# A change to a kernel

A Trainium2 kernel in raw Bass. Each change is traced through the code before it is run; then its result is given, and at the end why.

## The inputs

From the reference program:

~~~python
kernel_name = 'mk_decoder_postln_d1_seqx_r4_83a4ff'
~~~

The reference program's inputs, by name, type and shape:

~~~text
x: float32 [32, 256, 256]
ctx_1024: float32 [32, 120, 256]
L0_attn_basis: float32 [256, 256]
L0_attn_q_coeffs: float32 [64, 256]
L0_attn_k_coeffs: float32 [64, 256]
L0_attn_v_coeffs: float32 [64, 256]
L0_attn_o_coeffs: float32 [64, 256]
L0_attn_decay_logit: float32 []
L0_attn_out_scale: float32 []
L0_xattn_Wq: float32 [256, 256]
L0_xattn_Wk: float32 [256, 256]
L0_xattn_Wv: float32 [256, 256]
L0_xattn_Wcq: float32 [256, 256]
L0_xattn_Wck: float32 [256, 256]
L0_xattn_Wcv: float32 [256, 256]
L0_xattn_gamma: float32 [256]
L0_xattn_beta: float32 [256]
L0_xattn_W1: float32 [256, 256]
L0_xattn_b1: float32 [256]
L0_ffn_router_w: float32 [16, 256]
L0_ffn_router_b: float32 [16]
L0_ffn_w1: float32 [1024, 256]
L0_ffn_b1: float32 [1024]
L0_ffn_w2: float32 [256, 1024]
L0_ffn_b2: float32 [256]
~~~

## The kernel

This version passes the check below. Parts that the changes do not touch are left out, as marked.

~~~python
from contextlib import ExitStack
import concourse.bass as bass
from concourse import mybir
ALU = mybir.AluOpType
ACT = mybir.ActivationFunctionType
AX = mybir.AxisListType
F32 = mybir.dt.float32
F32R = mybir.dt.float32r
BF16 = mybir.dt.bfloat16
P = 128
BIG = 1e30
EPS_BLOCK = 1e-5
EPS_XATTN = 1e-3
# ... lines 14 to 22 left out
def decoder_kernel(nc, x, xT, ctxT, basisT, qcT, kcT, vcT, ocT, decay_logit, out_scale,
                   WqT, WkT, Wv, WcqT, WckT, Wcv, gamma, beta, gammaC, betaC, W1, b1, rwT, rb, w1T, fb1, w2T, fb2, out):
    NB, S, E = x.shape
    SC = ctxT.shape[2]
    KC = E // P
    TC = S // P
    CH = qcT.shape[1]
    FF = w1T.shape[1]
    FC = FF // P
    NBLK = rwT.shape[1]
    BLK = FF // NBLK
    TOPK = NBLK // 4
    assert S == 256 and E == 256 and FC == 8
    SCALE = float(E) ** -0.5
    LAG = max(lag for _, lag in ORDER)
    SENT = 4
    NE = NBLK + SENT
    ctx = ExitStack()
    with ctx:
        def sb(name, shape, dt=F32):
            return ctx.enter_context(nc.sbuf_tensor(name, shape, dt))
        def sem(name):
            return ctx.enter_context(nc.semaphore(name))
        def bank(name):
            return ctx.enter_context(nc.psum_tensor(name, [P, 512], F32))
        pA, pB, pV, pC, pD, pE = (bank(n) for n in ("pA", "pB", "pV", "pC", "pD", "pE"))
        pH = [bank("pH0"), bank("pH1")]
        ident = sb("ident", [P, P])
        ident_bf = sb("ident_bf", [P, P], BF16)
        causal_bf = sb("causal_bf", [P, P], BF16)
        dmask = sb("dmask", [P, 384])
        qkv_w = sb("qkv_w", [P, KC, 3 * CH])
        o_wT = sb("o_wT", [CH, E])
        M_hi, M_lo = sb("M_hi", [P, KC, E], F32R), sb("M_lo", [P, KC, E], F32R)
        Wv_hi, Wv_lo = sb("Wv_hi", [P, KC, E], F32R), sb("Wv_lo", [P, KC, E], F32R)
        McT = sb("McT", [P, KC, E])
        Wcv_sb = sb("Wcv_sb", [P, KC, E])
        W1_hi, W1_lo = sb("W1_hi", [P, KC, E], F32R), sb("W1_lo", [P, KC, E], F32R)
        w1_hi, w1_lo = sb("w1_hi", [P, KC, FF], F32R), sb("w1_lo", [P, KC, FF], F32R)
        w2_hi, w2_lo = sb("w2_hi", [P, FC, E], F32R), sb("w2_lo", [P, FC, E], F32R)
        rw_sb = sb("rw_sb", [P, KC, NBLK])
        rb_row = sb("rb_row", [P, TC, NBLK])
        g_row, be_row = sb("g_row", [P, TC, E]), sb("be_row", [P, TC, E])
        b1_row, b2_row = sb("b1_row", [P, TC, E]), sb("b2_row", [P, TC, E])
        g_col, be_col = sb("g_col", [P, KC]), sb("be_col", [P, KC])
# ... lines 68 to 83 stand in the diff
        qT, kT = sb("qT", [CH, S]), sb("kT", [CH, S])
        v_sb = sb("v_sb", [P, TC, CH])
        dsc = sb("dsc", [P, 384])
# ... lines 87 to 93 stand in the diff
        V = shared(2)
        pr = sb("pr", [P, 384])
        prT = sb("prT", [P, 384])
        nmax, ssum, rsum = sb("nmax", [P, TC]), sb("ssum", [P, TC]), sb("rsum", [P, TC])
        asum = shared(3)
        z2 = shared(8)
        hg = shared(4)
        h = [sb(f"h_{i}", [P, TC, E]) for i in range(2)]
        N_sb = [sb(f"N_sb{i}", [P, KC, SC]) for i in range(2)]
        Vc = [sb(f"Vc{i}", [P, E]) for i in range(2)]
# ... lines 104 to 107 left out
        csum = shared(5)
        z3 = shared(6)
        h2g = shared(7)
        h2 = [sb(f"h2_{i}", [P, TC, E]) for i in range(2)]
        z3T_hi, z3T_lo = sb("z3T_hi", [P, KC, S], F32R), sb("z3T_lo", [P, KC, S], F32R)
        fpre = sb("fpre", [P, TC, E])
        fsum = sb("fsum", [P, TC, E])
        z4 = sb("z4", [P, TC, E])
# ... lines 116 to 122 stand in the diff
        logit = sb("logit", [P, TC, NBLK])
        lmax = sb("lmax", [P, TC])
        prob = sb("prob", [P, TC, NE])
        top8 = sb("top8", [P, TC, 8])
        top4 = sb("top4", [P, TC, 8])
        struck = sb("struck", [P, TC, NE])
        nmask = sb("nmask", [P, TC, NBLK], BF16)
# ... lines 130 to 153 stand in the diff
        s_hhi = [sem(f"s_hid_hi{f}") for f in range(4)]
        s_hlo = [sem(f"s_hid_lo{f}") for f in range(4)]
        s_stat = {k: sem(f"s_stat{k}") for k in LN}
        s_mv = {k: sem(f"s_mv{k}") for k in LN}
        s_ve = {k: sem(f"s_ve{k}") for k in LN}
        s_rstd = {k: sem(f"s_rstd{k}") for k in LN}
        s_ln = {k: sem(f"s_ln{k}") for k in LN}
        def after(eng, which, n):
            if not isinstance(n, int) or n > 0:
                eng.wait_ge(which, n)
        def after_apart(eng, which, n, own):
            if not isinstance(n, int):
                n = eng.snap(n)
                eng.wait_ge(own, 1)
            after(eng, which, n)
        def loads(b, par):
            return 8 * (b - par) + 16
        def run(eng, steps, tail=None):
# ... lines 172 to 181 left out
            with eng.Fori(first, NB - 1, 2) as i:
                turn(i, 0)
# ... lines 184 to 227 stand in the diff
                after(sp, s["qkv_mm"], b - 1)
                sp.dma_start(xT_sb[par][:, :, :], xT[b].rearrange("(k p) t -> p k t", p=P)).then_inc(s_xT[par], 16)
                after(sp, s["ctx_mm"], b - 1)
                sp.dma_start(ctx_sb[par][:, :, :], ctxT[b].rearrange("(k p) t -> p k t", p=P)).then_inc(s_ctx[par], 16)
# ... lines 232 to 240 stand in the diff
                    store(j, (par + lag + 1) % 2)
            first = LAG + 2 + LAG % 2
# ... lines 243 to 246 left out
                turn(i + 1, 1)
            for i in range(NB, NB + lag + 1):
# ... lines 249 to 300 stand in the diff
                after(pool, s_ve[k], b + 1)
                pool.tensor_tensor(rstd[k][:, :], ve[k][:, :], half[:, :], ALU.pow).then_inc(s_rstd[k], 1)
            def affine(z, zg, out_t, s_g, s_b, b):
                pool.tensor_tensor(zg[:, :, :], z[:, :, :], g_row[:, :, :], ALU.mult).then_inc(s_g, 1)
                after(pool, s_g, b + 1)
                pool.tensor_tensor(out_t[:, :, :], zg[:, :, :], be_row[:, :, :], ALU.add).then_inc(s_b, 1)
# ... lines 307 to 314 left out
            def cpv(b, par):
                norm_scale(3, b, eps_xattn)
            def ln3(b, par):
# ... lines 318 to 324 stand in the diff
            def w1(b, par):
                norm_scale(4, b, eps_xattn)
# ... lines 327 to 335 left out
                pool.tensor_tensor(x2b[par][:, :, :], x2[:, :, :], b2_row[:, :, :], ALU.add).then_inc(s["x2b"], 1)
# ... lines 337 to 340 left out
        def _(pe):
            def product(out_ap, terms):
                for n, (lhs, rhs) in enumerate(terms):
                    mm = pe.matmul(out_ap, lhs, rhs, start=(n == 0), stop=(n == len(terms) - 1))
                return mm
            def split(lhs_hi, lhs_lo, rhs_hi, rhs_lo):
# ... lines 347 to 372 stand in the diff
                for c in range(TC):
                    mm = product(pA[:, S + CH * c:S + CH * c + CH],
                                 [(xT_sb[par][:, k, cols(c)], qkv_w[:, k, 2 * CH:3 * CH]) for k in range(KC)])
                mm.then_inc(s["qkv_mm"], 1)
            def sc(b, par):
                after(pe, s["v"], b + 1)
                product(pA[:, 0:256], [(kT[:, P:S], qT[:, :])])
                product(pA[:, 256:384], [(kT[:, 0:P], qT[:, 0:P])]).then_inc(s["sc_mm"], 1)
            def ret_(b, par):
                after(pe, s["dsc"], b + 1)
                pe.matmul(pA[0:CH, 0:S], v_sb[:, 1, :], dsc[:, 0:256], start=True, stop=False)
# ... lines 384 to 394 stand in the diff
                    product(pV[:, SC * c:SC * c + SC],
                            [(McT[:, k, cols(c)], ctx_sb[par][:, k, :]) for k in range(KC)])
                product(pV[0:SC, 256:512], [(ctx_sb[par][:, k, :], Wcv_sb[:, k, :]) for k in range(KC)])\
                    .then_inc(s["ctx_mm"], 1)
            def turned(bank_ap, src):
                for k in range(KC):
                    for c in range(TC):
# ... lines 402 to 411 stand in the diff
                    for k in range(KC):
                        terms += split(M_hi[:, k, cols(c)], M_lo[:, k, cols(c)], x1T_hi[:, k, :], x1T_lo[:, k, :])
# ... lines 414 to 419 stand in the diff
                    terms = []
                    for k in range(KC):
                        terms += split(x1T_hi[:, k, cols(c)], x1T_lo[:, k, cols(c)], Wv_hi[:, k, :], Wv_lo[:, k, :])
                    mm = product(pV[:, cols(c, E)], terms)
                mm.then_inc(s["v_mm"], 1)
            def s_(b, par):
# ... lines 426 to 431 left out
                pe.matmul(pB[:, 256:384], ident_bf[:, :], causal_bf[:, :], start=False, stop=True)\
                    .then_inc(s["s_mm"], 1)
            def pt(b, par):
                after(pe, s["ssum"], b + 1)
                for c in range(3):
                    mm = pe.transpose(pB[:, cols(c)], pr[:, cols(c)], ident[:, :])
                mm.then_inc(s["pt_mm"], 1)
            def pv(b, par):
                after(pe, s["prT"], b + 1)
                after(pe, s["V"], b + 1)
# ... lines 442 to 453 stand in the diff
                mm.then_inc(s["cs_mm"], 1)
            def cpt(b, par):
                after(pe, s["csm"], b + 1)
                for c in range(TC):
                    mm = pe.transpose(pC[0:SC, cols(c)], prc[:, c, :], ident[:, :])
                mm.then_inc(s["cpt_mm"], 1)
            def cpv(b, par):
                after(pe, s["prcT"], b + 1)
                after(pe, s["Vc"], b + 1)
                for c in range(TC):
# ... lines 464 to 473 stand in the diff
                    for k in range(KC):
                        terms += split(z3T_hi[:, k, cols(c)], z3T_lo[:, k, cols(c)], W1_hi[:, k, :], W1_lo[:, k, :])
# ... lines 476 to 485 stand in the diff
                                 [(x2T[:, k, cols(c)], rw_sb[:, k, :]) for k in range(KC)])
                mm.then_inc(s["lg_mm"], 1)
            def mt(b, par):
                after(pe, s["nmask"], b + 1)
                for c in range(TC):
                    mm = pe.transpose(pE[0:NBLK, cols(c, 64)].bitcast(BF16), nmask[:, c, :], ident_bf[:, :])
# ... lines 492 to 497 stand in the diff
                        after(pe, s["ysum"], b)
                    elif f == 1:
# ... lines 500 to 502 left out
                    for n in range(2):
# ... lines 504 to 508 left out
                        mm = product(pH[f % 2][:, cols(n, S)], terms)
                    mm.then_inc(s_hmm[f], 1)
# ... lines 511 to 516 stand in the diff
                        terms += split(hid_hi[:, k, cols(c)], hid_lo[:, k, cols(c)], w2_hi[:, k, :], w2_lo[:, k, :])
                    for n, (lhs, rhs) in enumerate(terms):
                        if n == 18 and c == 0:
                            after(pe, s_hlo[3], b + 1)
                        mm = pe.matmul(pH[0][:, cols(c, E)], lhs, rhs, start=(n == 0), stop=(n == len(terms) - 1))
                    if c == TC - 1:
                        mm.then_inc(s["y_mm"], 1)
# ... lines 524 to 526 left out
                         h0=hidden(0), h1=hidden(1), h2=hidden(2), h3=hidden(3), y0=output(0), y1=output(1)))
        def flat(t):
# ... lines 529 to 563 stand in the diff
                after(act, s["x1Tl"], b + 1)
                act.activation(flat(x1T), pB[:, :], ACT.Copy).then_inc(s["x1T"], 1)
# ... lines 566 to 592 left out
                copy(prcT[0:SC, :], pC[0:SC, 0:S], s["cpt_mm"], b + 1, s["prcT"])
            def z3t(b, par):
# ... lines 595 to 601 stand in the diff
                after(act, s["struck"], b)
                for c in range(TC):
                    a = act.activation(prob[:, c, 0:NBLK], logit[:, c, :], ACT.Exp, bias=lmax[:, c:c + 1])
                a.then_inc(s["prob"], 1)
# ... lines 606 to 614 left out
                return step
            run(act, dict(qkv=qkv, ret=ret_, ctx=ctx_, x1t=x1t, g=g, v=v, s=s_, pt=pt, zt=zt, cs=cs, cpt=cpt, z3t=z3t,
# ... lines 617 to 657 stand in the diff
            def stats(k, src, s_src, b):
                after(dve, s_src, b + 1)
# ... lines 660 to 666 stand in the diff
            def normed(k, dst, src, b):
                after(dve, s_rstd[k], b + 1)
# ... lines 669 to 671 left out
                t.then_inc(s_ln[k], 1)
            def sc(b, par):
                after(dve, s["sc_mm"], b + 1)
                dve.tensor_tensor(dsc[:, :], pA[:, 0:384], dmask[:, :], ALU.mult).then_inc(s["dsc"], 1)
            def out1(b, par):
                dve.wait_ge(s_x[par], loads(b, par))
                after(dve, s["out1_mm"], b + 1)
                dve.tensor_tensor(flat(x1p), pA[:, :], flat(x_sb[par]), ALU.add).then_inc(s["x1p"], 1)
                stats(1, x1p, s["x1p"], b)
            def ln1(b, par):
# ... lines 682 to 687 stand in the diff
                after(dve, s["s_mm"], b + 1)
                dve.tensor_reduce(nmax[:, 0:1], pB[:, 256:384], AX.X, ALU.max, negate=True)
                dve.tensor_reduce(nmax[:, 1:2], pB[:, 0:256], AX.X, ALU.max, negate=True).then_inc(s["smax"], 1)
            def pv(b, par):
                after(dve, s["ssum"], b + 1)
                dve.reciprocal(rsum[:, :], ssum[:, :]).then_inc(s["rsum"], 1)
# ... lines 694 to 727 left out
                dve.tensor_tensor(flat(fpre), pD[:, :], flat(b1_row), ALU.add).then_inc(s["fpre"], 1)
# ... lines 729 to 748 left out
            def lg(b, par):
                after(dve, s["lg_mm"], b + 1)
                after(dve, s["prob"], b)
                dve.tensor_tensor(flat(logit), pE[:, 0:TC * NBLK], flat(rb_row), ALU.add).then_inc(s["logit"], 1)
# ... lines 753 to 765 stand in the diff
                after(dve, s["struck"], b + 1)
                dve.tensor_scalar(nmask[:, :, :], struck[:, :, 0:NBLK], -1.5, -BIG, ALU.is_gt, ALU.mult)\
                    .then_inc(s["nmask"], 1)
# ... lines 769 to 797 left out
    def flat(a):
        return np.ascontiguousarray(np.asarray(a).reshape(-1))
# ... lines 800 to 821 left out
~~~

## The check

Each version is built for the chip and then run in the instruction-level simulator with its race detector on. The run must end, and the outputs must be finite and agree with the reference within bounds. A version can fail by a data race, a semaphore race, a deadlock, NaN or inf, wrong values, a read of memory that it has not written, or a refusal by the build. The simulator fills memory that was never written with NaN and refuses most reads of bytes that still belong to an earlier tile.

## Change 1, to the kernel above

~~~diff
--- before.py
+++ after.py
@@ -68,16 +68,25 @@
         NX = NBLK + 3
         expand = sb("expand", [NX, FC, P], BF16)
         half, eps_block, eps_xattn = sb("half", [P, TC]), sb("eps_block", [P, TC]), sb("eps_xattn", [P, TC])
-        work = sb("work", [P, 10, 512])
+        work = sb("work", [P, 16, 512])
         def shared(n):
             return work[:, n, :].rearrange("p (a b) -> p a b", a=2)
         big1 = work[:, 0:4, :].rearrange("p n e -> p (n e)").rearrange("p (k f) -> p k f", k=KC)
+        big2 = work[:, 10:14, :].rearrange("p (n t) e -> p n t e", t=2).rearrange("p n t e -> p (n t e)")\
+            .rearrange("p (c e) -> p c e", c=FC)
         raw = {n: shared(4 + i) for i, n in enumerate("abcd")}
+        raw_v, raw_1 = shared(14), shared(15)
         basis_sb, coef = shared(8), shared(9)
         scal = sb("scal", [P, 8])
         be_wide = sb("be_wide", [P, KC, P])
         b1_parts = sb("b1_parts", [1, 3, FF], BF16)
         b1_rest = sb("b1_rest", [1, 2, FF])
+        powers = sb("powers", [P, 3])
+        power_of = sb("power_of", [P, 3])
+        decay_col = sb("decay_col", [P, 3])
+        power_step = sb("power_step", [P, 3], mybir.dt.int32)
+        mirror = sb("mirror", [P, 256])
+        power_dram = nc.dram_tensor("power_dram", (1, 3 * P), F32, kind="Internal")
         x_sb = [sb(f"x_sb{i}", [P, TC, E]) for i in range(2)]
         xT_sb = [sb(f"xT_sb{i}", [P, KC, S]) for i in range(2)]
         ctx_sb = [sb(f"ctx_sb{i}", [P, KC, SC]) for i in range(2)]
@@ -87,7 +96,7 @@
         ret = sb("ret", [CH, S])
         x1p = shared(0)
         x1 = [sb(f"x1_{i}", [P, TC, E]) for i in range(2)]
-        x1c = [sb(f"x1c_{i}", [P, TC, E]) for i in range(2)]
+        x1c = [shared(10 + i) for i in range(2)]
         x1T = sb("x1T", [P, KC, S])
         x1T_hi, x1T_lo = sb("x1T_hi", [P, KC, S], F32R), sb("x1T_lo", [P, KC, S], F32R)
         G = shared(1)
@@ -116,7 +125,7 @@
         z4g, z4b = sb("z4g", [P, TC, E]), shared(9)
         x2p = sb("x2p", [P, TC, E])
         x2 = sb("x2", [P, TC, E])
-        x2b = [sb(f"x2b_{i}", [P, TC, E]) for i in range(2)]
+        x2b = [shared(12 + i) for i in range(2)]
         x2T = sb("x2T", [P, KC, S])
         x2T_hi = [sb(f"x2T_hi{i}", [P, KC, S], F32R) for i in range(2)]
         x2T_lo = [sb(f"x2T_lo{i}", [P, KC, S], F32R) for i in range(2)]
@@ -130,24 +139,28 @@
         maskT = [sb(f"maskT{i}", [NX, S], BF16) for i in range(2)]
         hid_hi, hid_lo = sb("hid_hi", [P, FC, S], F32R), sb("hid_lo", [P, FC, S], F32R)
         ysum = sb("ysum", [P, TC, E])
-        o_sb = [sb(f"o_sb{i}", [P, TC, E]) for i in range(2)]
+        o_sb = [shared(14 + i) for i in range(2)]
         LN = range(1, 7)
         st = {k: sb(f"st{k}", [P, TC, 6]) for k in LN}
         mv = {k: sb(f"mv{k}", [P, TC, 2]) for k in LN}
         ve = {k: sb(f"ve{k}", [P, TC]) for k in LN}
         rstd = {k: sb(f"rstd{k}", [P, TC]) for k in LN}
-        s_ld, s_ld2, s_ld3 = sem("s_ld"), sem("s_ld2"), sem("s_ld3")
-        s_c = {e: sem(f"s_c_{e}") for e in ("pool", "pe", "act", "dve", "dma")}
-        s_chain = sem("s_chain")
+        loaded = {n: sem(f"loaded_{n}") for n in
+                  ("scal", "attn", "M", "Mc", "xattn", "b1", "w1", "w2", "rows")}
+        made = {n: sem(f"made_{n}") for n in
+                ("ident", "expand", "fills", "neg", "raised", "eneg", "decay", "powers", "pow_dma", "dmask",
+                 "attn_mm", "attn_w", "M_mm", "hi", "lo", "Mc_mm", "Mc",
+                 "be_wide", "be_mm", "b1_row", "ffn_hi", "ffn_lo",
+                 "bias_parts", "bias_rows")}
         s_x = [sem(f"s_x{i}") for i in range(2)]
         s_xT = [sem(f"s_xT{i}") for i in range(2)]
         s_ctx = [sem(f"s_ctx{i}") for i in range(2)]
         s_st = [sem(f"s_st{i}") for i in range(2)]
-        names = ("qkv_mm q k v sc_mm dsc ret_mm ret out1_mm x1p "
-                 "ctx_mm N Vc x1t_mm x1T x1Th x1Tl g_mm G v_mm V s_mm smax ssum pt_mm prT rsum pv_mm asum hg h "
+        names = ("qkv_mm v sc_mm dsc ret_mm ret out1_mm x1p "
+                 "ctx_mm Vc x1t_mm x1T x1Th x1Tl g_mm G v_mm V s_mm smax ssum pt_mm prT rsum pv_mm asum hg h "
                  "zt_mm hT cs_mm cmax csm cpt_mm prcT rsumc cpv_mm csum h2g h2 x1c "
                  "z3t_mm z3h z3l w1_mm fpre fsum z4g z4b x2p x2b "
-                 "x2t_mm x2T x2Th x2Tl lg_mm logit lmax prob top8 top4 struck nmask mt_mm maskT "
+                 "x2t_mm x2Th x2Tl lg_mm logit lmax prob top8 top4 struck nmask mt_mm maskT "
                  "y_mm ysum").split()
         s = {n: sem(f"s_{n}") for n in names}
         s_hmm = [sem(f"s_h_mm{f}") for f in range(4)]
@@ -184,44 +197,54 @@
                 turn(i + 1, 1)
             for i in range(NB, NB + LAG):
                 turn(i, i % 2)
-        def half_tile(t, c):
-            return t[:, c, :]
+        def ready(eng, b, *what):
+            if isinstance(b, int) and b == 0:
+                for name, n in what:
+                    eng.wait_ge(made[name], n)
         block = ctx.enter_context(nc.Block())
         @block.sync
         def _(sp):
             def rows(w):
                 return w.rearrange("(k p) n -> p k n", p=P)
-            def fetch(dst, src, landed=s_ld):
-                sp.dma_start(dst, src).then_inc(landed, 16)
-            fetch(basis_sb[:, :, :], rows(basisT))
-            for n, w in enumerate((qcT, kcT, vcT, ocT)):
-                fetch(coef[:, :, n * CH:(n + 1) * CH], rows(w))
-            fetch(scal[:, 0:1], decay_logit.partition_broadcast(P))
-            fetch(scal[:, 1:2], out_scale.partition_broadcast(P))
-            for n, w in zip("abcd", (WqT, WkT, WcqT, WckT)):
-                fetch(raw[n][:, :, :], rows(w))
-            fetch(g_col[:, :], gammaC)
-            fetch(be_col[:, :], betaC)
-            for t in range(TC):
-                fetch(g_row[:, t, :], gamma.partition_broadcast(P))
-                fetch(be_row[:, t, :], beta.partition_broadcast(P))
-                fetch(b1_row[:, t, :], b1.partition_broadcast(P))
-                fetch(b2_row[:, t, :], fb2.partition_broadcast(P))
-                fetch(rb_row[:, t, :], rb.partition_broadcast(P))
-            fetch(Wcv_sb[:, :, :], rows(Wcv))
-            fetch(rw_sb[:, :, :], rows(rwT))
-            fetch(b1_rest[:, 0, :], fb1.rearrange("(o n) -> o n", o=1))
-            fetch(big1[:, :, :], rows(w1T))
-            sp.wait_ge(s_c["pe"], 3)
-            fetch(raw["a"][:, :, :], rows(Wv), s_ld2)
-            fetch(raw["b"][:, :, :], rows(W1), s_ld2)
-            sp.wait_ge(s_c["dve"], 2)
-            fetch(big1[:, :, :].rearrange("p k (c n) -> p (k c) n", n=E), rows(w2T), s_ld3)
-            sp.wait_ge(s_c["dve"], 5)
-            sp.wait_ge(s_c["pool"], 5)
-            for n in range(3):
-                sp.dma_start(expand[NBLK + n:NBLK + n + 1, :, :],
-                             b1_parts[:, n, :].rearrange("o (c m) -> o c m", m=P)).then_inc(s_c["dma"], 16)
+            def fetch(dst, src, group):
+                sp.dma_start(dst, src).then_inc(loaded[group], 16)
+            def first_loads():
+                fetch(scal[:, 0:1], decay_logit.partition_broadcast(P), "scal")
+                fetch(scal[:, 1:2], out_scale.partition_broadcast(P), "scal")
+                fetch(basis_sb[:, :, :], rows(basisT), "attn")
+                for n, w in enumerate((qcT, kcT, vcT, ocT)):
+                    fetch(coef[:, :, n * CH:(n + 1) * CH], rows(w), "attn")
+                load(0, 0)
+                fetch(raw["a"][:, :, :], rows(WqT), "M")
+                fetch(raw["b"][:, :, :], rows(WkT), "M")
+                fetch(raw["c"][:, :, :], rows(WcqT), "Mc")
+                fetch(raw["d"][:, :, :], rows(WckT), "Mc")
+                fetch(Wcv_sb[:, :, :], rows(Wcv), "xattn")
+                fetch(raw_v[:, :, :], rows(Wv), "xattn")
+                fetch(g_col[:, :], gammaC, "xattn")
+                fetch(be_col[:, :], betaC, "xattn")
+                fetch(raw_1[:, :, :], rows(W1), "xattn")
+                for t in range(TC):
+                    fetch(g_row[:, t, :], gamma.partition_broadcast(P), "rows")
+                    fetch(be_row[:, t, :], beta.partition_broadcast(P), "rows")
+                    fetch(b1_row[:, t, :], b1.partition_broadcast(P), "rows")
+                    fetch(b2_row[:, t, :], fb2.partition_broadcast(P), "rows")
+                    fetch(rb_row[:, t, :], rb.partition_broadcast(P), "rows")
+                fetch(rw_sb[:, :, :], rows(rwT), "rows")
+                fetch(b1_rest[:, 0, :], fb1.rearrange("(o n) -> o n", o=1), "b1")
+                fetch(big1[:, :, :], rows(w1T), "w1")
+                fetch(big2, rows(w2T), "w2")
+                sp.wait_ge(made["powers"], 2)
+                line = power_dram.ap()
+                sp.dma_start(line.rearrange("o (p q) -> (o p) q", q=3), powers[:, :]).then_inc(made["pow_dma"], 16)
+                sp.wait_ge(made["pow_dma"], 16)
+                hankel = bass.AP(tensor=line.tensor, offset=0, ap=[[1, P], [1, 256]])
+                sp.dma_start(mirror[:, :], hankel).then_inc(made["pow_dma"], 16)
+                sp.wait_ge(made["bias_parts"], 3)
+                sp.wait_ge(made["expand"], 3)
+                for n in range(3):
+                    sp.dma_start(expand[NBLK + n:NBLK + n + 1, :, :],
+                                 b1_parts[:, n, :].rearrange("o (c m) -> o c m", m=P)).then_inc(made["bias_rows"], 16)
             def load(b, par):
                 after(sp, s["x1p"], b - 1)
                 sp.dma_start(x_sb[par][:, :, :], x[b].rearrange("(t p) e -> p t e", p=P)).then_inc(s_x[par], 16)
@@ -232,9 +255,10 @@
             def store(b, par):
                 after(sp, s_ln[6], b + 1)
                 sp.dma_start(out[b].rearrange("(t p) e -> p t e", p=P), o_sb[par][:, :, :]).then_inc(s_st[par], 16)
+            first_loads()
             lag = dict(ORDER)["ln6"]
             def turn(i, par):
-                if not isinstance(i, int) or i < NB:
+                if not isinstance(i, int) or 0 < i < NB:
                     load(i, par)
                 j = i - lag - 1
                 if not isinstance(j, int) or 0 <= j < NB:
@@ -249,52 +273,48 @@
                 turn(i, i % 2)
             for par in range(2):
                 sp.wait_ge(s_st[par], 16 * (NB // 2))
-        N_LD = 16 * (1 + 4 + 2 + 4 + 2 + 5 * TC + 4)
         @block.gpsimd
         def _(pool):
-            done = s_c["pool"]
-            pool.memset(ident[:, :], 0.0).then_inc(done, 1)
-            pool.memset(causal_bf[:, :], 0.0).then_inc(done, 1)
-            pool.memset(expand[:, :, :], 1.0).then_inc(done, 1)
-            pool.wait_ge(done, 3)
+            pool.memset(scal[:, 2:3], 2.718281828459045).then_inc(made["neg"], 1)
+            pool.iota(power_step[:, :], pattern=[[1, 3]], base=-P, channel_multiplier=3).then_inc(made["raised"], 1)
+            pool.wait_ge(made["raised"], 1)
+            pool.tensor_copy(power_of[:, :], power_step[:, :]).then_inc(made["raised"], 1)
+            pool.wait_ge(loaded["scal"], 32)
+            pool.tensor_scalar(scal[:, 3:4], scal[:, 0:1], -1.0, 0.0, ALU.mult, ALU.add).then_inc(made["neg"], 1)
+            pool.wait_ge(made["neg"], 2)
+            pool.tensor_tensor(scal[:, 4:5], scal[:, 2:3], scal[:, 3:4], ALU.pow).then_inc(made["eneg"], 1)
+            pool.memset(ident[:, :], 0.0).then_inc(made["ident"], 1)
+            pool.wait_ge(made["ident"], 1)
             pool.affine_select(out=ident[:, :], in_=ident[:, :], compare_op=ALU.not_equal, fill=1.0, base=0,
-                               pattern=[[-1, P]], channel_multiplier=1).then_inc(done, 1)
+                               pattern=[[-1, P]], channel_multiplier=1).then_inc(made["ident"], 1)
+            pool.wait_ge(made["decay"], 2)
+            pool.tensor_tensor(powers[:, :], decay_col[:, :], power_of[:, :], ALU.pow).then_inc(made["powers"], 1)
+            pool.wait_ge(made["powers"], 1)
+            pool.affine_select(out=powers[:, :], in_=powers[:, :], compare_op=ALU.is_ge, fill=0.0, base=-P,
+                               pattern=[[1, 3]], channel_multiplier=3).then_inc(made["powers"], 1)
+            pool.memset(half[:, :], -0.5).then_inc(made["fills"], 1)
+            pool.memset(eps_block[:, :], EPS_BLOCK).then_inc(made["fills"], 1)
+            pool.memset(eps_xattn[:, :], EPS_XATTN).then_inc(made["fills"], 1)
+            pool.memset(causal_bf[:, :], 0.0).then_inc(made["ident"], 1)
+            pool.wait_ge(made["ident"], 3)
             pool.affine_select(out=causal_bf[:, :], in_=causal_bf[:, :], compare_op=ALU.is_ge, fill=-BIG, base=0,
-                               pattern=[[-1, P]], channel_multiplier=1).then_inc(done, 1)
+                               pattern=[[-1, P]], channel_multiplier=1).then_inc(made["ident"], 1)
+            pool.tensor_copy(ident_bf[:, :], ident[:, :]).then_inc(made["ident"], 1)
             ex = expand[0:NBLK, :, :]
-            pool.wait_ge(done, 5)
+            pool.memset(expand[:, :, :], 1.0).then_inc(made["expand"], 1)
+            pool.wait_ge(made["expand"], 1)
             pool.affine_select(out=ex, in_=ex, compare_op=ALU.is_ge, fill=0.0, base=0,
-                               pattern=[[P, FC], [1, P]], channel_multiplier=-BLK).then_inc(done, 1)
-            pool.wait_ge(done, 6)
+                               pattern=[[P, FC], [1, P]], channel_multiplier=-BLK).then_inc(made["expand"], 1)
+            pool.wait_ge(made["expand"], 2)
             pool.affine_select(out=ex, in_=ex, compare_op=ALU.is_ge, fill=0.0, base=BLK - 1,
-                               pattern=[[-P, FC], [-1, P]], channel_multiplier=BLK).then_inc(done, 1)
-            pool.tensor_copy(ident_bf[:, :], ident[:, :]).then_inc(done, 1)
-            pool.memset(half[:, :], -0.5).then_inc(done, 1)
+                               pattern=[[-P, FC], [-1, P]], channel_multiplier=BLK).then_inc(made["expand"], 1)
             for par in range(2):
-                pool.memset(maskT[par][:, :], 1.0).then_inc(done, 1)
-            pool.memset(prob[:, :, :], -1.0).then_inc(done, 1)
-            pool.memset(top4[:, :, :], -1.0).then_inc(done, 1)
-            steps = x2p[:, :, :].rearrange("p t e -> p (t e)")[:, 0:384].bitcast(mybir.dt.int32)
-            pool.iota(steps[:, 0:256], pattern=[[-1, 256]], base=P - 1, channel_multiplier=1).then_inc(done, 1)
-            pool.iota(steps[:, 256:384], pattern=[[-1, P]], base=-1, channel_multiplier=1).then_inc(done, 1)
-            pool.memset(scal[:, 2:3], 2.718281828459045).then_inc(done, 1)
-            pool.memset(eps_block[:, :], EPS_BLOCK).then_inc(done, 1)
-            pool.memset(eps_xattn[:, :], EPS_XATTN).then_inc(done, 1)
-            pool.wait_ge(s_ld, N_LD)
-            pool.wait_ge(done, 18)
-            pool.tensor_scalar(scal[:, 3:4], scal[:, 0:1], -1.0, 0.0, ALU.mult, ALU.add).then_inc(done, 1)
-            raised = x2[:, :, :].rearrange("p t e -> p (t e)")[:, 0:384]
-            pool.tensor_copy(raised, steps).then_inc(done, 1)
-            pool.wait_ge(done, 20)
-            pool.tensor_tensor(scal[:, 4:5], scal[:, 2:3], scal[:, 3:4], ALU.pow).then_inc(done, 1)
-            pool.wait_ge(s_c["dve"], 6)
-            pool.tensor_tensor(dmask[:, :], fpre[:, :, :].rearrange("p t e -> p (t e)")[:, 0:384],
-                               fsum[:, :, :].rearrange("p t e -> p (t e)")[:, 0:384], ALU.pow).then_inc(done, 1)
-            pool.wait_ge(done, 22)
-            pool.affine_select(out=dmask[:, 0:256], in_=dmask[:, 0:256], compare_op=ALU.is_ge, fill=0.0, base=P - 1,
-                               pattern=[[-1, 256]], channel_multiplier=1).then_inc(done, 1)
-            pool.affine_select(out=dmask[:, 256:384], in_=dmask[:, 256:384], compare_op=ALU.is_ge, fill=0.0, base=-1,
-                               pattern=[[-1, P]], channel_multiplier=1).then_inc(done, 1)
+                pool.memset(maskT[par][:, :], 1.0).then_inc(made["fills"], 1)
+            pool.memset(prob[:, :, :], -1.0).then_inc(made["fills"], 1)
+            pool.memset(top4[:, :, :], -1.0).then_inc(made["fills"], 1)
+            pool.wait_ge(made["fills"], 3)
+            pool.wait_ge(loaded["rows"], 16 * (5 * TC + 1))
+            own = made["fills"]
             def norm_scale(k, b, eps):
                 after(pool, s_mv[k], b + 1)
                 pool.tensor_tensor(ve[k][:, :], mv[k][:, :, 1], eps[:, :], ALU.add).then_inc(s_ve[k], 1)
@@ -318,7 +338,8 @@
                 after(pool, s_ln[3], b + 1)
                 after(pool, s["fsum"], b - 1)
                 affine(z3, h2g, h2[par], s["h2g"], s["h2"], b)
-                after_apart(pool, s_ln[1], b + 1, done)
+                ready(pool, b, ("ffn_hi", 2), ("ffn_lo", 2))
+                after_apart(pool, s_ln[1], b + 1, own)
                 after(pool, s["x2p"], b - 1)
                 pool.tensor_scalar(x1c[par][:, :, :], x1[par][:, :, :], 1.0, 0.0, ALU.mult, ALU.add)\
                     .then_inc(s["x1c"], 1)
@@ -347,26 +368,28 @@
                 return [(lhs_hi, rhs_hi), (lhs_hi, rhs_lo), (lhs_lo, rhs_hi)]
             def cols(c, n=P):
                 return slice(c * n, (c + 1) * n)
-            done = s_c["pe"]
-            pe.wait_ge(s_ld, N_LD)
+            pe.wait_ge(loaded["attn"], 16 * 5)
             for c in range(KC):
-                product(pA[:, 192 * c:192 * c + 192],
-                        [(basis_sb[:, k, cols(c)], coef[:, k, 0:3 * CH]) for k in range(KC)])
-            product(pB[0:CH, 0:E], [(coef[:, k, 3 * CH:4 * CH], basis_sb[:, k, :]) for k in range(KC)]).then_inc(done, 1)
-            for c in range(KC):
-                mm = product(pC[:, cols(c, E)], [(raw["a"][:, k, cols(c)], raw["b"][:, k, :]) for k in range(KC)])
-            mm.then_inc(done, 1)
-            for c in range(KC):
-                mm = product(pD[:, cols(c, E)], [(raw["d"][:, k, cols(c)], raw["c"][:, k, :]) for k in range(KC)])
-            mm.then_inc(done, 1)
-            pe.wait_ge(s_ld2, 32)
-            pe.wait_ge(s_c["dve"], 1)
-            product(pE[:, 0:E], [(be_wide[:, k, :], raw["b"][:, k, :]) for k in range(KC)]).then_inc(done, 1)
-            pe.wait_ge(s_c["dve"], 10)
-            pe.wait_ge(s_c["act"], 10)
-            pe.wait_ge(s_c["pool"], 24)
-            pe.wait_ge(s_c["dma"], 48)
+                mm = product(pA[:, 192 * c:192 * c + 192],
+                             [(basis_sb[:, k, cols(c)], coef[:, k, 0:3 * CH]) for k in range(KC)])
+            mm.then_inc(made["attn_mm"], 1)
+            product(pB[0:CH, 0:E], [(coef[:, k, 3 * CH:4 * CH], basis_sb[:, k, :]) for k in range(KC)])\
+                .then_inc(made["attn_mm"], 1)
+            def weights():
+                pe.wait_ge(loaded["M"], 32)
+                for c in range(KC):
+                    mm = product(pC[:, cols(c, E)], [(raw["a"][:, k, cols(c)], raw["b"][:, k, :]) for k in range(KC)])
+                mm.then_inc(made["M_mm"], 1)
+                pe.wait_ge(loaded["Mc"], 32)
+                for c in range(KC):
+                    mm = product(pD[:, cols(c, E)], [(raw["d"][:, k, cols(c)], raw["c"][:, k, :]) for k in range(KC)])
+                mm.then_inc(made["Mc_mm"], 1)
+                pe.wait_ge(loaded["xattn"], 80)
+                pe.wait_ge(made["be_wide"], 1)
+                product(pE[:, 0:E], [(be_wide[:, k, :], raw_1[:, k, :]) for k in range(KC)])\
+                    .then_inc(made["be_mm"], 1)
             def qkv(b, par):
+                ready(pe, b, ("attn_w", 1))
                 pe.wait_ge(s_xT[par], loads(b, par))
                 after(pe, s["x1p"], b)
                 product(pA[:, 0:S], [(qkv_w[:, k, 0:2 * CH], xT_sb[par][:, k, :]) for k in range(KC)])
@@ -384,11 +407,17 @@
                 pe.matmul(pA[0:CH, 0:P], v_sb[:, 0, :], dsc[:, 256:384], start=False, stop=True)\
                     .then_inc(s["ret_mm"], 1)
             def out1(b, par):
+                ready(pe, b, ("attn_w", 2))
                 after(pe, s["ret"], b + 1)
                 for c in range(TC):
                     mm = product(pA[:, cols(c, E)], [(ret[:, cols(c)], o_wT[:, :])])
                 mm.then_inc(s["out1_mm"], 1)
+                if isinstance(b, int) and b == 0:
+                    weights()
             def ctx_(b, par):
+                ready(pe, b, ("Mc", 1))
+                if isinstance(b, int) and b == 0:
+                    pe.wait_ge(loaded["xattn"], 80)
                 pe.wait_ge(s_ctx[par], loads(b, par))
                 after(pe, s["V"], b)
                 for c in range(KC):
@@ -402,10 +431,12 @@
                         mm = pe.transpose(bank_ap[:, S * k + P * c:S * k + P * c + P], src[:, c, cols(k)], ident[:, :])
                 return mm
             def x1t(b, par):
+                ready(pe, b, ("ident", 5))
                 after(pe, s_ln[1], b + 1)
                 after(pe, s["asum"], b)
                 turned(pB, x1[par]).then_inc(s["x1t_mm"], 1)
             def g(b, par):
+                ready(pe, b, ("lo", 1))
                 after(pe, s["x1T"], b + 1)
                 for c in range(KC):
                     terms = []
@@ -414,6 +445,7 @@
                     mm = product(pB[:, cols(c, S)], terms)
                 mm.then_inc(s["g_mm"], 1)
             def v(b, par):
+                ready(pe, b, ("lo", 2))
                 after(pe, s["x1Tl"], b + 1)
                 after(pe, s["Vc"], b + 1)
                 for c in range(TC):
@@ -442,12 +474,13 @@
                 product(pB[:, 0:256], [(prT[:, 256:384], V[:, 0, :])])
                 product(pB[:, 256:512], [(prT[:, cols(c)], V[:, c, :]) for c in range(TC)]).then_inc(s["pv_mm"], 1)
             def zt(b, par):
+                ready(pe, b, ("hi", 2))
                 after(pe, s_ln[2], b + 1)
                 after(pe, s["csum"], b)
                 turned(pC, z2).then_inc(s["zt_mm"], 1)
             def cs(b, par):
                 after(pe, s["hT"], b + 1)
-                after(pe, s["N"], b + 1)
+                after(pe, s["Vc"], b + 1)
                 for c in range(TC):
                     mm = product(pC[:, SC * c:SC * c + SC],
                                  [(hT[:, k, cols(c)], N_sb[par][:, k, :]) for k in range(KC)])
@@ -464,10 +497,12 @@
                     mm = product(pC[:, cols(c, E)], [(prcT[0:SC, cols(c)], Vc[par][0:SC, :])])
                 mm.then_inc(s["cpv_mm"], 1)
             def z3t(b, par):
+                ready(pe, b, ("Mc", 1))
                 after(pe, s_ln[3], b + 1)
                 after(pe, s["fpre"], b)
                 turned(pD, z3).then_inc(s["z3t_mm"], 1)
             def w1(b, par):
+                ready(pe, b, ("lo", 4))
                 after(pe, s["z3l"], b + 1)
                 for c in range(TC):
                     terms = []
@@ -476,10 +511,13 @@
                     mm = product(pD[:, cols(c, E)], terms)
                 mm.then_inc(s["w1_mm"], 1)
             def x2t(b, par):
+                ready(pe, b, ("b1_row", 2))
                 after(pe, s_ln[5], b + 1)
                 after(pe, s["maskT"], b)
                 turned(pE, x2).then_inc(s["x2t_mm"], 1)
             def lg(b, par):
+                if isinstance(b, int) and b == 0:
+                    pe.wait_ge(loaded["rows"], 16 * (5 * TC + 1))
                 after(pe, s["x2Tl"], b + 1)
                 for c in range(TC):
                     mm = product(pE[:, NBLK * c:NBLK * c + NBLK],
@@ -492,6 +530,9 @@
                 mm.then_inc(s["mt_mm"], 1)
             def hidden(f):
                 def step(b, par):
+                    ready(pe, b, ("ffn_hi", 1), ("ffn_lo", 1))
+                    if isinstance(b, int) and b == 0:
+                        pe.wait_ge(made["bias_rows"], 48)
                     after(pe, s["maskT"], b + 1)
                     after(pe, s["x2Tl"], b + 1)
                     if f == 0:
@@ -511,6 +552,7 @@
                 return step
             def output(c):
                 def step(b, par):
+                    ready(pe, b, ("ffn_hi", 2), ("ffn_lo", 2))
                     after(pe, s_hlo[2], b + 1)
                     terms = []
                     for k in range(FC):
@@ -529,35 +571,44 @@
             return t[:, :, :].rearrange("p a b -> p (a b)")
         @block.scalar
         def _(act):
-            done = s_c["act"]
-            act.wait_ge(s_c["pe"], 1)
-            act.activation(flat(qkv_w), pA[:, 0:384], ACT.Copy).then_inc(done, 1)
-            act.activation(o_wT[:, :], pB[0:CH, 0:E], ACT.Copy, scale=scal[0:CH, 1:2]).then_inc(done, 1)
-            act.wait_ge(s_c["pe"], 2)
-            act.activation(flat(M_hi), pC[:, :], ACT.Copy, scale=SCALE).then_inc(done, 1)
-            act.wait_ge(s_c["pe"], 3)
-            act.activation(flat(McT), pD[:, :], ACT.Copy, scale=SCALE).then_inc(done, 1)
-            act.activation(flat(w1_hi), flat(big1), ACT.Copy).then_inc(done, 1)
-            act.wait_ge(s_ld2, 32)
-            act.activation(flat(Wv_hi), flat(raw["a"]), ACT.Copy).then_inc(done, 1)
-            for k in range(KC):
-                act.activation(W1_hi[:, k, :], raw["b"][:, k, :], ACT.Copy, scale=g_col[:, k:k + 1]).then_inc(done, 1)
-            act.wait_ge(s_ld3, 16)
-            act.wait_ge(done, 5)
-            act.activation(flat(w2_hi), flat(big1), ACT.Copy).then_inc(done, 1)
-            act.activation(flat(z4), pC[:, :], ACT.Copy, scale=SCALE).then_inc(done, 1)
+            act.wait_ge(made["attn_mm"], 1)
+            act.activation(flat(qkv_w), pA[:, 0:384], ACT.Copy).then_inc(made["attn_w"], 1)
+            act.wait_ge(made["attn_mm"], 2)
+            act.wait_ge(loaded["scal"], 32)
+            act.activation(o_wT[:, :], pB[0:CH, 0:E], ACT.Copy, scale=scal[0:CH, 1:2]).then_inc(made["attn_w"], 1)
+            def weights():
+                act.wait_ge(made["M_mm"], 1)
+                act.activation(flat(M_hi), pC[:, :], ACT.Copy, scale=SCALE).then_inc(made["hi"], 1)
+                act.activation(flat(z4), pC[:, :], ACT.Copy, scale=SCALE).then_inc(made["hi"], 1)
+                act.wait_ge(made["Mc_mm"], 1)
+                act.activation(flat(McT), pD[:, :], ACT.Copy, scale=SCALE).then_inc(made["Mc"], 1)
+                act.wait_ge(loaded["xattn"], 80)
+                act.activation(flat(Wv_hi), flat(raw_v), ACT.Copy).then_inc(made["hi"], 1)
+                for k in range(KC):
+                    act.activation(W1_hi[:, k, :], raw_1[:, k, :], ACT.Copy, scale=g_col[:, k:k + 1])\
+                        .then_inc(made["hi"], 1)
+            def ffn_weights():
+                act.wait_ge(loaded["w1"], 16)
+                act.activation(flat(w1_hi), flat(big1), ACT.Copy).then_inc(made["ffn_hi"], 1)
+                act.wait_ge(loaded["w2"], 16)
+                act.activation(flat(w2_hi), flat(big2), ACT.Copy).then_inc(made["ffn_hi"], 1)
             def copy(dst, src, after_sem, n, done_sem):
                 after(act, after_sem, n)
                 act.activation(dst, src, ACT.Copy).then_inc(done_sem, 1)
             def qkv(b, par):
-                copy(qT[:, :], pA[0:CH, 0:S], s["qkv_mm"], b + 1, s["q"])
-                act.activation(kT[:, :], pA[CH:2 * CH, 0:S], ACT.Copy).then_inc(s["k"], 1)
+                after(act, s["qkv_mm"], b + 1)
+                act.activation(qT[:, :], pA[0:CH, 0:S], ACT.Copy)
+                act.activation(kT[:, :], pA[CH:2 * CH, 0:S], ACT.Copy)
                 act.activation(flat(v_sb), pA[:, S:S + TC * CH], ACT.Copy).then_inc(s["v"], 1)
             def ret_(b, par):
                 copy(ret[:, :], pA[0:CH, 0:S], s["ret_mm"], b + 1, s["ret"])
+                if isinstance(b, int) and b == 0:
+                    weights()
+                    ffn_weights()
             def ctx_(b, par):
                 after(act, s["cpv_mm"], b - 1)
-                copy(flat(N_sb[par]), pV[:, 0:KC * SC], s["ctx_mm"], b + 1, s["N"])
+                after(act, s["ctx_mm"], b + 1)
+                act.activation(flat(N_sb[par]), pV[:, 0:KC * SC], ACT.Copy)
                 act.activation(Vc[par][0:SC, :], pV[0:SC, 256:512], ACT.Copy).then_inc(s["Vc"], 1)
             def x1t(b, par):
                 copy(flat(x1T_hi), pB[:, :], s["x1t_mm"], b + 1, s["x1Th"])
@@ -595,7 +646,8 @@
                 copy(flat(z3T_hi), pD[:, :], s["z3t_mm"], b + 1, s["z3h"])
             def x2t(b, par):
                 after(act, s_hmm[3], b - 1)
-                copy(flat(x2T), pE[:, :], s["x2t_mm"], b + 1, s["x2T"])
+                after(act, s["x2t_mm"], b + 1)
+                act.activation(flat(x2T), pE[:, :], ACT.Copy)
                 act.activation(flat(x2T_hi[par]), pE[:, :], ACT.Copy).then_inc(s["x2Th"], 1)
             def lg(b, par):
                 after(act, s["lmax"], b + 1)
@@ -617,41 +669,59 @@
                           x2t=x2t, lg=lg, mt=mt, h0=hidden(0), h1=hidden(1), h2=hidden(2), h3=hidden(3)))
         @block.vector
         def _(dve):
-            done = s_c["dve"]
-            dve.wait_ge(s_ld, N_LD)
-            for k in range(KC):
-                t = dve.tensor_scalar(be_wide[:, k, :], g_row[:, 0, 0:P], 0.0, be_col[:, k:k + 1], ALU.mult, ALU.add)
-            t.then_inc(done, 1)
-            dve.wait_ge(s_c["act"], 5)
-            dve.tensor_tensor(flat(w1_lo), flat(big1), flat(w1_hi).bitcast(F32), ALU.subtract).then_inc(done, 1)
-            dve.tensor_copy(b1_parts[:, 0, :], b1_rest[:, 0, :]).then_inc(s_chain, 1)
-            dve.wait_ge(s_chain, 1)
-            dve.tensor_tensor(b1_rest[:, 1, :], b1_rest[:, 0, :], b1_parts[:, 0, :], ALU.subtract).then_inc(done, 1)
-            dve.wait_ge(done, 3)
-            dve.tensor_copy(b1_parts[:, 1, :], b1_rest[:, 1, :]).then_inc(done, 1)
-            dve.wait_ge(done, 4)
-            dve.tensor_tensor(b1_parts[:, 2, :], b1_rest[:, 1, :], b1_parts[:, 1, :], ALU.subtract).then_inc(done, 1)
-            dve.wait_ge(s_c["pool"], 21)
-            dve.tensor_scalar(scal[:, 5:6], scal[:, 4:5], 1.0, None, ALU.add).then_inc(s_chain, 1)
-            dve.wait_ge(s_chain, 2)
-            dve.reciprocal(scal[:, 6:7], scal[:, 5:6]).then_inc(s_chain, 1)
-            dve.tensor_scalar(flat(fsum)[:, 0:384], flat(x2)[:, 0:384], 0.0, None, ALU.max).then_inc(s_chain, 1)
-            dve.wait_ge(s_chain, 4)
-            dve.tensor_scalar(flat(fpre)[:, 0:384], flat(fsum)[:, 0:384], 0.0, scal[:, 6:7], ALU.mult, ALU.add)\
-                .then_inc(done, 1)
-            dve.wait_ge(s_c["act"], 8)
-            dve.tensor_tensor(flat(Wv_lo), flat(raw["a"]), flat(Wv_hi).bitcast(F32), ALU.subtract).then_inc(done, 1)
-            for k in range(KC):
-                t = dve.scalar_tensor_tensor(W1_lo[:, k, :], raw["b"][:, k, :], g_col[:, k:k + 1],
-                                             W1_hi[:, k, :].bitcast(F32), ALU.mult, ALU.subtract)
-            dve.wait_ge(s_c["pe"], 4)
-            for c in range(TC):
-                t = dve.tensor_tensor(b1_row[:, c, :], pE[:, 0:E], b1_row[:, c, :], ALU.add)
-            t.then_inc(done, 1)
-            dve.wait_ge(s_c["act"], 10)
-            dve.tensor_tensor(flat(w2_lo), flat(big1), flat(w2_hi).bitcast(F32), ALU.subtract).then_inc(done, 1)
-            dve.tensor_tensor(flat(M_lo), flat(z4), flat(M_hi).bitcast(F32), ALU.subtract).then_inc(done, 1)
-            dve.wait_ge(s_c["pool"], 24)
+            dve.wait_ge(made["eneg"], 1)
+            dve.tensor_scalar(scal[:, 5:6], scal[:, 4:5], 1.0, None, ALU.add).then_inc(made["decay"], 1)
+            dve.wait_ge(made["decay"], 1)
+            dve.reciprocal(scal[:, 6:7], scal[:, 5:6]).then_inc(made["neg"], 1)
+            dve.wait_ge(made["neg"], 3)
+            dve.wait_ge(made["raised"], 2)
+            dve.tensor_scalar(decay_col[:, :], power_of[:, :], 0.0, scal[:, 6:7], ALU.mult, ALU.add)\
+                .then_inc(made["decay"], 1)
+            dve.wait_ge(made["pow_dma"], 32)
+            dve.tensor_copy(dmask[:, 0:256], mirror[:, ::-1]).then_inc(made["dmask"], 1)
+            dve.tensor_copy(dmask[:, 256:384], mirror[:, P - 1::-1]).then_inc(made["dmask"], 1)
+            dve.wait_ge(made["dmask"], 2)
+            own = made["dmask"]
+            def weights():
+                dve.wait_ge(loaded["xattn"], 80)
+                dve.wait_ge(loaded["rows"], 16 * (5 * TC + 1))
+                for k in range(KC):
+                    t = dve.tensor_scalar(be_wide[:, k, :], g_row[:, 0, 0:P], 0.0, be_col[:, k:k + 1],
+                                          ALU.mult, ALU.add)
+                t.then_inc(made["be_wide"], 1)
+                dve.wait_ge(made["hi"], 2)
+                dve.tensor_tensor(flat(M_lo), flat(z4), flat(M_hi).bitcast(F32), ALU.subtract)\
+                    .then_inc(made["lo"], 1)
+                dve.wait_ge(made["hi"], 3)
+                dve.tensor_tensor(flat(Wv_lo), flat(raw_v), flat(Wv_hi).bitcast(F32), ALU.subtract)\
+                    .then_inc(made["lo"], 1)
+                dve.wait_ge(made["hi"], 5)
+                for k in range(KC):
+                    dve.scalar_tensor_tensor(W1_lo[:, k, :], raw_1[:, k, :], g_col[:, k:k + 1],
+                                             W1_hi[:, k, :].bitcast(F32), ALU.mult, ALU.subtract)\
+                        .then_inc(made["lo"], 1)
+                dve.wait_ge(made["be_mm"], 1)
+                for c in range(TC):
+                    dve.tensor_tensor(b1_row[:, c, :], pE[:, 0:E], b1_row[:, c, :], ALU.add)\
+                        .then_inc(made["b1_row"], 1)
+            def ffn_weights():
+                parts = made["bias_parts"]
+                dve.wait_ge(loaded["b1"], 16)
+                dve.tensor_copy(b1_parts[:, 0, :], b1_rest[:, 0, :]).then_inc(parts, 1)
+                dve.wait_ge(parts, 1)
+                dve.tensor_tensor(b1_rest[:, 1, :], b1_rest[:, 0, :], b1_parts[:, 0, :], ALU.subtract)\
+                    .then_inc(made["b1_row"], 1)
+                dve.wait_ge(made["b1_row"], 3)
+                dve.tensor_copy(b1_parts[:, 1, :], b1_rest[:, 1, :]).then_inc(parts, 1)
+                dve.wait_ge(parts, 2)
+                dve.tensor_tensor(b1_parts[:, 2, :], b1_rest[:, 1, :], b1_parts[:, 1, :], ALU.subtract)\
+                    .then_inc(parts, 1)
+                dve.wait_ge(made["ffn_hi"], 1)
+                dve.tensor_tensor(flat(w1_lo), flat(big1), flat(w1_hi).bitcast(F32), ALU.subtract)\
+                    .then_inc(made["ffn_lo"], 1)
+                dve.wait_ge(made["ffn_hi"], 2)
+                dve.tensor_tensor(flat(w2_lo), flat(big2), flat(w2_hi).bitcast(F32), ALU.subtract)\
+                    .then_inc(made["ffn_lo"], 1)
             def rest(lo, bank_t, hi, s_hi, b, s_lo):
                 after(dve, s_hi, b + 1)
                 dve.tensor_tensor(flat(lo), bank_t[:, :], flat(hi).bitcast(F32), ALU.subtract).then_inc(s_lo, 1)
@@ -660,7 +730,7 @@
                 for c in range(TC):
                     t = dve.bn_stats(st[k][:, c, :], src[:, c, :])
                 t.then_inc(s_stat[k], 1)
-                after_apart(dve, s_stat[k], b + 1, done)
+                after_apart(dve, s_stat[k], b + 1, own)
                 for c in range(TC):
                     t = dve.bn_aggr(mv[k][:, c, :], st[k][:, c, :])
                 t.then_inc(s_mv[k], 1)
@@ -682,6 +752,9 @@
                 after(dve, s["x1c"], b - 1)
                 after(dve, s["asum"], b - 1)
                 normed(1, x1[par], x1p, b)
+                if isinstance(b, int) and b == 0:
+                    weights()
+                    ffn_weights()
             def x1t(b, par):
                 rest(x1T_lo, pB, x1T_hi, s["x1Th"], b, s["x1Tl"])
             def s_(b, par):
@@ -753,13 +826,13 @@
                 after(dve, s["logit"], b + 1)
                 dve.tensor_reduce(lmax[:, :], logit[:, :, :], AX.X, ALU.max, negate=True).then_inc(s["lmax"], 1)
             def mt(b, par):
-                after_apart(dve, s["prob"], b + 1, done)
+                after_apart(dve, s["prob"], b + 1, own)
                 for c in range(TC):
                     t = dve.max(top8[:, c, :], prob[:, c, 0:NBLK])
                 t.then_inc(s["top8"], 1)
                 after(dve, s["top8"], b + 1)
                 dve.tensor_copy(top4[:, :, 0:TOPK], top8[:, :, 0:TOPK]).then_inc(s["top4"], 1)
-                after_apart(dve, s["top4"], b + 1, done)
+                after_apart(dve, s["top4"], b + 1, own)
                 for c in range(TC):
                     t = dve.match_replace(struck[:, c, :], top4[:, c, :], prob[:, c, :], -2.0)
                 t.then_inc(s["struck"], 1)
~~~

### Trace

1. The diff, in order.
- Buffers: `work` goes from 10 to 16 slots. `big2` is slots 10-13, `raw_v` 14, `raw_1` 15. New small tiles are `powers`, `power_of`, `decay_col`, `power_step`, `mirror` and DRAM `power_dram`.
- `x1c` moves to slots 10/11, `x2b` to 12/13, `o_sb` to 14/15.
- Semaphores: `s_ld*`, `s_c`, `s_chain` and q, k, N, x2T go; `loaded` (9) and `made` (24) come. `ready` waits only for b == 0.
- Sync: `first_loads` issues the weight loads and `load(0, 0)`; turns load only for i > 0.
- Pool: new mask chain through `powers`; setup reordered; `own` replaces `done`.
- PE: attention weights first; `weights()` inside out1(0); `ready` waits per step.
- Scalar: `weights()` and `ffn_weights()` inside ret_(0); one increment per group in qkv, ctx_ and x2t.
- Vector: decay and dmask first; `weights()` and `ffn_weights()` inside ln1(0).

2. Space. `work` grows by 6 × 512 × 4 = 12288 bytes per partition. Six private [P,2,256] fp32 tiles of 2048 bytes leave, also 12288. New: `mirror` 1024 and four 12-byte tiles, about 1.1 KiB. Growth is small, and the total cannot be formed with lines left out. Semaphores: 33 added, 13 removed; the printed ones stay near 150, below the 256 that the Trainium skill gives.

3. Is the new mask right? `power_step[p,q] = 3p + q - 128`, so element m of the flat line holds exponent m - 128, zeroed below m = 128. The hankel pattern gives `mirror[p,j] = line[p+j]`, with largest index 127 + 255 = 382 < 384. `dmask[:, 0:256]` from `mirror[:, ::-1]` has exponent p + 255 - j - 128 = p + 127 - j, the old base P-1. The second part has p + 127 - j - 128 = p - 1 - j, the old base -1. The Trainium skill says a DMA reading what another wrote must wait for its completion; `sp.wait_ge(made["pow_dma"], 16)` stands between them, and Vector waits for 32. The values agree.

4. Can the `neg` count be met by the wrong increment? Pool adds 1 and 2, waits for 2, then raises `eneg`. Vector's third increment follows its wait on `eneg`, so 3 can only come last. `decay` is raised by Vector alone. Closed.

5. Does the setup deadlock? Pool raises `eneg` after `scal` lands; Vector makes `decay` 2; Pool makes `powers` 2; Sync does both DMAs; Vector makes dmask. Sync then waits for `bias_parts` 3, which Vector reaches in ln1(0). That needs `load(0, 0)`, already issued. In `weights()`, Vector gives `be_wide` before waiting for `hi`, and PE gives `M_mm` before waiting for `be_wide`. No cycle in these lines. ORDER is left out, so the turns of block 1 relative to ln1(0) cannot be checked.

6. New aliases in slots 10-15. `x1c` (10/11) is written by Pool after `ready(pool, b, ("ffn_hi", 2), ("ffn_lo", 2))`, hence after both readers of `big2`. `x2b` (12/13) comes later on Pool. `o_sb` (14/15) is written at the end of the block, after `x2t` waited for `b1_row` 2; Vector reaches that after its `raw_v`/`raw_1` reads, and PE's `be_mm` precedes it. Those close.

7. The old aliases in slots 0-9 now live beside running steps. `basis_sb` and `coef` (8, 9) are read before `attn_mm` 2; `z2` is written in ln2, after PE's later steps. `raw` a-d (4-7) are read by PE in `weights()`; `hg` in slot 4 is written after the pv product, later on PE. Closed.

8. Slots 0-3 are `big1`: `work[:, 0:4, :]`, [P, 2, 1024], filled by `fetch(big1[:, :, :], rows(w1T), "w1")`, with no wait before it in `first_loads`. Its readers are Scalar's `act.activation(flat(w1_hi), flat(big1), ...)` in ret_(0) and Vector's `w1_lo` in ln1(0). Who else writes there? `x1p = shared(0)`, `G = shared(1)`, `V = shared(2)`, `asum = shared(3)`.

9. G, V and asum: is each late enough? G needs `g_mm`, which needs x1T, which Scalar writes after `act`'s `x1Tl` wait. Vector raises x1Tl in x1t(0), after ln1(0) with its `ffn_weights()`. So both reads of `big1` are done. V and asum come later still. These three close.

10. Is `x1p` late enough? Vector's out1(0) runs `dve.wait_ge(s_x[par], loads(b, par))`, `after(dve, s["out1_mm"], b + 1)`, then `dve.tensor_tensor(flat(x1p), pA[:, :], flat(x_sb[par]), ALU.add)`. `loads(0,0)` is 16, on x only. `out1_mm` 1 comes from PE before its own `weights()`. No wait on `loaded["w1"]` precedes it; Vector waits for `ffn_hi` only in ln1(0), after `normed(1, x1[par], x1p, b)`. Before the change all steps stood behind the setup waits; those went with the removed lines.

11. Could the w1T load be ordered through Sync? It is issued before the `powers` DMA, whose completion Vector sees through `pow_dma` 32. The Trainium skill's DMA page says completion is not FIFO per issuing engine, so a later DMA's full count says nothing about w1T having landed. The load of slot 0 and the x1p write are unordered.

12. Even with w1T landed early, Scalar raises `s["ret"]` and then goes to `weights()` and `ffn_weights()`. Its read of `big1` waits for `M_mm`, `Mc_mm`, `xattn` and `w1`. PE's out1 waits for `attn_w` 2 and `ret`, and Vector's x1p write for `s_x` and for `out1_mm`, which PE raises before `M_mm`. So Scalar's read of slot 0 and Vector's write of slot 0 have no wait between them. The bytes are identical: k = 0, f 0..511 of w1T is `work[:, 0, :]`. If x1p wins, w1_hi holds activations instead of weights for hidden columns 0..511, and values are wrong as well.

13. Weighing: the mask, the counts and the upper slots hold. The x1p write over `big1` lacks ordering against the w1T DMA and against Scalar's read, on every schedule. Wrong values would follow from the same overlap, but the race detector should report first. The forecast is a data race on `work` slot 0.

Verdict before the run: it fails with a data race (chance of passing: 4 in 100).

### Result

The version failed with a data race.

~~~text
RaceCondition: Single-core race (core 0)
READ(work) without proper synchronization with prior op WRITE(work) which is DVE instruction #7, but this READ is only synchronized with DVE instructions through #6.
Prior Instruction I-3142 : DVE TensorTensor wait:S[s_out1_mm]>=1 out=[dt.float32@work_set:[[8192, 128], [1, 512]]] in=[dt.float32@pA_set:[[512, 128], [1, 512]], dt.float32@x_sb0_set:[[512, 128], [1, 512]]] op=AluOpType.add  update:S[s_x1p]++1
Current Instruction I-2658 : ACT Activation wait:S[loaded_w1]>=16 out=[dt.float32r@w1_hi_set:[[2048, 128], [1, 2048]]] in=[dt.float32@work_set:[[8192, 128], [1, 2048]], 0, 1, 0] func=ActivationFunctionType.Copy  update:S[made_ffn_hi]++1
~~~

## Trying a fix

Step 12 found this. The message's prior I-3142, DVE instruction #7, is out1(0)'s `x1p` write; the current I-2658 is Scalar's `w1_hi` read of `big1`, synchronised only through #6, `dsc`. Exchanging slots 0 and 8 gives `x1p` already consumed bytes and `z2` the late-safe ones.

~~~diff
--- before.py
+++ after.py
@@ -95,5 +95,5 @@
         dsc = sb("dsc", [P, 384])
         ret = sb("ret", [CH, S])
-        x1p = shared(0)
+        x1p = shared(8)
         x1 = [sb(f"x1_{i}", [P, TC, E]) for i in range(2)]
         x1c = [shared(10 + i) for i in range(2)]
@@ -106,5 +106,5 @@
         nmax, ssum, rsum = sb("nmax", [P, TC]), sb("ssum", [P, TC]), sb("rsum", [P, TC])
         asum = shared(3)
-        z2 = shared(8)
+        z2 = shared(0)
         hg = shared(4)
         h = [sb(f"h_{i}", [P, TC, E]) for i in range(2)]
~~~

In slot 8, `x1p` follows `out1_mm`, hence PE's `basis_sb` reads and, through `loaded["attn"]`, their loads. In slot 0, `z2` comes after ln1(0), where Vector waited for `ffn_hi` 2 and read `big1` itself. Each tile keeps a slot of its own, and neither space nor counts change. The remaining risk is a fault hidden behind the first, in the turn order or in left-out lines; the printed aliases all close. Chance of passing: 87 in 100.

The patched version passed the check.

The run confirms that `x1p` in slot 8 and `z2` in slot 0 pass the check; the patched version was not run on a chip. It cures the fault by placement, with no added wait, and the printed lines show no part of the change given up. The two lines were tested only together. The call that writes `z2` stands in left-out lines: that it is Vector's, later than ln1(0), is read from the printed wait on `s_ln[2]` in PE's zt and from the printed increment in `normed`. That the turn order raises no deadlock was a guess at the left-out `ORDER`, which the run bears out.

## Why change 1 failed

The rule is the message's: a read needs synchronization with the prior write. The removed `dve.wait_ge(s_ld, N_LD)` and the later setup waits, passed before any block step, kept this apart in the passing kernel.

A chip could be harmed (not run): in the failing version w1T must stay in slot 0 until Scalar reads it, and `x1p` can overwrite it first, so the weights can be lost.

The trace in hindsight. The forecast was right. Step 12 decided it: Scalar's read and Vector's write of slot 0 have "no wait between them". Step 10 gave the missing wait on Vector's side. The recounts hold: 33 semaphores added and 13 removed, 149 printed in all, 12288 bytes moved each way, and mask exponents p + 127 - j and p - 1 - j. Step 5 left one doubt on the left-out `ORDER`; the patched version, with the same turns, ends in the simulator. Step 11's pair, the w1T load against `x1p`, is not in the message, and the step claims too much; step 13 repeats the claim where it says that order against the w1T DMA is lacking. The Trainium skill's page "DMA: Bandwidth & Descriptors" says that a later DMA's full count proves nothing about the engines which that DMA does not use, but also that each engine's increment lands after every earlier write from that engine, and both of these 128-partition transfers use 16. The patched version has neither pair, since `x1p` left slot 0 while `big1` stayed.

To carry over. When setup work is moved in among the first block's steps, list each scratch slot that a weight load shares with a step's tile, and look for what puts every reader of the weights before the first write by that step: a wait, a chain of waits or an explicit drain.
